# A change to a kernel

A Trainium2 kernel in raw Bass. Each change is traced through the code before it is run; then its result is given, and at the end why.

## The inputs

From the reference program:

~~~python
kernel_name = 'mk_gps_d1_gnn_r8_0a5db4'
~~~

The reference program's inputs, by name, type and shape:

~~~text
x: float32 [1250, 1024]
src: int32 [40000]
dst: int32 [40000]
L0_gnn_W_self0: float32 [1024, 1024]
L0_gnn_W_neigh0: float32 [1024, 1024]
L0_gnn_b0: float32 [1024]
L0_gnn_W_self1: float32 [1024, 1024]
L0_gnn_W_neigh1: float32 [1024, 1024]
L0_gnn_b1: float32 [1024]
L0_mix_Wq: float32 [1024, 1024]
L0_mix_Wk: float32 [1024, 1024]
L0_mix_Wv: float32 [1024, 1024]
L0_mix_proj: float32 [1024, 256]
L0_ffn_Wq: float32 [4, 1024, 1024]
L0_ffn_bq: float32 [4, 1024]
L0_ffn_Wk: float32 [4, 1024, 1024]
L0_ffn_bk: float32 [4, 1024]
L0_ffn_Wv: float32 [4, 1024, 1024]
L0_ffn_bv: float32 [4, 1024]
L0_ffn_Wg1: float32 [1024, 128]
L0_ffn_bg1: float32 [128]
L0_ffn_Wg2: float32 [128, 4]
L0_ffn_bg2: float32 [4]
L0_ffn_Wo: float32 [1024, 1024]
L0_ffn_bo: float32 [1024]
~~~

## The kernel

This version passes the check below. Parts that the changes do not touch are left out, as marked.

~~~python
import concourse.bass as bass
from concourse import mybir
from contextlib import ExitStack
class Count:
    def __init__(self):
        self.n, self.turn, self.per = 0, None, 0
    def add(self):
        self.n += 1
        return self.n if self.turn is None else self.turn * self.per + self.n
    def enter(self, turn, per):
        self.turn, self.per, self.start = turn, per, self.n
    def leave(self, turns):
        assert self.n - self.start == self.per, (self.n - self.start, self.per)
# ... lines 14 to 20 stand in the diff
    u32 = mybir.dt.uint32
    ALU, ACT, AX = mybir.AluOpType, mybir.ActivationFunctionType, mybir.AxisListType
    ds = bass.ds
    R, D = x.shape
    T = 125
    NT = R // T
    KB = D // 128
# ... lines 28 to 32 left out
    PF_ = proj.shape[1]
    PB = PF_ // 128
    DW = 32
    NW = -(-R // DW)
    AW = NW * DW
    KW = NT * DW
    NE = fWq.shape[0]
    H, HD = 16, 64
    WQ = 256
# ... lines 42 to 47 stand in the diff
    assert R == NT * T and E == ET * T and ET == NG * GE and NW % 2 == 0
    ctx = ExitStack()
    with ctx:
        def sb(name, shape, dt=f32):
            return ctx.enter_context(nc.sbuf_tensor(name, shape, dt))
        def sem(name):
            return ctx.enter_context(nc.semaphore(name))
        ident = sb("ident", [128, 128])
        ones = sb("ones", [128, 128])
        onesr = sb("onesr", [128, 2], f32r)
        b0c = sb("b0c", [128, KB])
        deginvB = sb("deginvB", [128, R])
        deginv = sb("deginv", [T, NT])
        degmax = sb("degmax", [1, 2])
        slow = sb("slow", [1, 1], i32)
        st6 = sb("st6", [T, 2, 6])
# ... lines 64 to 70 stand in the diff
        gidx = sb("gidx", [1, 8], u32)
        gidxf = sb("gidxf", [1, 8])
        hid = sb("hid", [128, 1])
# ... lines 74 to 81 stand in the diff
        arena = sb("arena", [128, ARENA // 4])
        def at(name, shape, dt, offset):
            return nc.alloc_sbuf_tensor_at(name, shape, dt, offset=base_at + offset)
        XTh = at("XTh", [128, KB, R], f32r, 0)
        XTl = at("XTl", [128, KB, R], f32r, 40000)
        o = 80000
        Wst = at("Wst", [128, 2, KB // 2, WQ], f32, o)
        o += 8192
        Wh = [at(f"Wh{i}", [128, KB, WQ], f32r, o + 8192 * i) for i in range(2)]
        Wl = [at(f"Wl{i}", [128, KB, WQ], f32r, o + 16384 + 8192 * i) for i in range(2)]
        o += 32768
        G0 = o
# ... lines 94 to 139 left out
        ot2 = [at(f"ot2{c}", [128, 4, CM], f32, G0 + 16384 + 6720 * c) for c in range(2)]
# ... lines 141 to 147 left out
        b2 = at("b2", [T, 2, D], f32, G0 + 10048)
        x2s = at("x2s", [T, 2, D], f32, G0 + 18240)
        x2n = at("x2n", [T, 2, D], f32, G0 + 26432)
        V0 = G0 + 40960
        y1h = at("y1h", [T, NT, D], f32r, V0)
        wg1 = at("wg1", [128, KB, 128], f32, G0 + 34816)
        wg2 = at("wg2", [128, NE], f32, G0 + 38912)
        bgr = at("bgr", [1, 8], f32, G0 + 38944)
# ... lines 156 to 169 stand in the diff
        ps = ctx.enter_context(nc.psum_tensor("ps", [128, 8 * 512], f32))
        def bank(i, p=128, n=512, c=0):
            return ps[0:p, 512 * i + c:512 * i + c + n]
# ... lines 173 to 179 stand in the diff
        for name, m in zip(names, tiles):
            N[name], HI[name], STORED[name] = n, h, st
            n += m
# ... lines 183 to 189 stand in the diff
        SIZE = dict(zip(names, tiles))
        def slot_free(ph, u, i):
            k = ORDER.index(ph)
            before = 0 if k == 0 else N[ORDER[k - 1]] + SIZE[ORDER[k - 1]] * (3 + u) // 4
            same = N[ph] + SIZE[ph] * (1 + u) // 4
            if isinstance(i, int):
# ... lines 196 to 213 left out
        s_acc = sem("s_acc")
        s_hi = sem("s_hi")
        s_done = sem("s_done")
        s_st = [sem(f"s_st{k}") for k in range(4)]
        s_dve = sem("s_dve")
# ... lines 219 to 237 left out
        s_T = sem("s_T")
        s_Thi = sem("s_Thi")
        s_Tlo = sem("s_Tlo")
# ... lines 241 to 262 left out
        s_b2 = [sem(f"s_b2{k}") for k in range(2)]
        s_x2 = [sem(f"s_x2{k}") for k in range(2)]
        s_x2n = sem("s_x2n")
        s_pool = sem("s_pool")
# ... lines 267 to 281 stand in the diff
        xt = x.rearrange("(t p) c -> t p c", p=T)
        def wait_apart(eng, sem_, value):
            eng.wait_ge(sem_, value)
            if not isinstance(value, int):
                eng.sem_inc(s_passed, 1)
        @block.sync
        def _(sp):
            for k in range(4):
                sp.sem_inc(s_st[k], 16)
# ... lines 291 to 299 left out
            sp.wait_ge(s_acc, N["KV"])
# ... lines 301 to 311 left out
            def store_cols(ph, outs, tb, per_quarter_blocks=2):
                with sp.Fori(0, 2) as i:
                    for j in range(12):
                        u, b, c = j // 6, j // 3 % 2, j % 3
                        c0, cn = CH[c]
                        slot = (N[ph] + j) % 4
                        sp.wait_ge(s_done, i * 12 + (4 + N[ph] + j + 1))
                        for o_, t_ in zip(outs, tb):
                            dst_ = o_[ds(i * 512 + (2 * u + b) * 128, 128), c0:c0 + cn]
                            sp.dma_start(dst_, t_[:, slot, 0:cn]).then_inc(s_st[slot], 16)
            def store_rows(ph, outs, tb):
                with sp.Fori(0, 2) as i:
                    for j in range(2 * NT):
                        u, t = j // NT, j % NT
                        slot = (N[ph] + j) % 4
                        sp.wait_ge(s_done, i * (2 * NT) + (4 + N[ph] + j + 1))
                        for o_, t_ in zip(outs, tb):
                            sp.dma_start(o_[t * T:(t + 1) * T, ds(i * 512 + u * WQ, WQ)], t_[0:T, slot, 0:WQ])\
                              .then_inc(s_st[slot], 16)
            def stored(ph_next):
                for k in range(4):
                    sp.wait_ge(s_st[k], STORED[ph_next])
# ... lines 334 to 368 left out
            for t in range(NT + 1):
                if t < NT:
                    if t >= 2:
                        sp.wait_ge(s_acc, N["X2"] + 2 * (t - 1))
                    sp.dma_start(adt[t % 2][:, :, :].bitcast(f32), adv[:, :, t * T:(t + 1) * T])\
                      .then_inc(s_at[t % 2], 16)
                    if t >= 2:
                        sp.wait_ge(s_done, 4 + N["X2"] + 2 * (t - 1))
                    sp.dma_start(b2[:, t % 2, :], base[t * T:(t + 1) * T, :]).then_inc(s_b2[t % 2], 16)
                if t >= 1:
                    sp.wait_ge(s_done, 4 + N["X2"] + 2 * t)
                    sp.dma_start(x2d[(t - 1) * T:t * T, :], x2s[:, (t - 1) % 2, :]).then_inc(s_x2[(t - 1) % 2], 16)
# ... lines 381 to 385 left out
                        sp.dma_start(bg1c[:, :], bg1.rearrange("(p a) -> p a", a=1)).then_inc(s_gw, 16)
            sp.wait_ge(s_acc, N["Q"])
            for k_, b_ in enumerate((fbq, fbk, fbv)):
# ... lines 389 to 409 stand in the diff
                sp.wait_ge(s_st[k], ST_END)
            sp.wait_ge(s_x2[0], 16 * (NT // 2))
            sp.wait_ge(s_x2[1], 16 * (NT // 2))
# ... lines 413 to 418 stand in the diff
            g.affine_select(out=ident[:, :], in_=ident[:, :], compare_op=ALU.not_equal, fill=1.0,
                            base=0, pattern=[[-1, 128]], channel_multiplier=1).then_inc(s_const, 1)
            imp = dict(allow_small_or_imprecise_dtypes=True)
            g.iota(iot[:, :], pattern=[[1, KW]], base=0, channel_multiplier=0, **imp).then_inc(s_const, 1)
            g.iota(tk[:, :], pattern=[[KW, NW]], base=0, channel_multiplier=0, **imp).then_inc(s_const, 1)
            g.iota(iotw[:, :], pattern=[[1, NW]], base=0, channel_multiplier=0, **imp).then_inc(s_const, 1)
            g.iota(iot4[:, :], pattern=[[1, NE]], base=0, channel_multiplier=0, **imp).then_inc(s_const, 1)
            g.iota(pcol[:, 0:1], pattern=[[0, 1]], base=NG, channel_multiplier=-1, **imp).then_inc(s_const, 1)
            g.iota(pcol[:, 1:2], pattern=[[0, 1]], base=1, channel_multiplier=1, **imp).then_inc(s_const, 1)
# ... lines 428 to 433 left out
            def cols_(i, u):
                c0 = i * 512 + u * WQ
# ... lines 436 to 480 left out
            g.wait_ge(s_gate, 1)
# ... lines 482 to 490 left out
            for q in range(12):
                for kh in range(2):
                    g.wait_ge(s_comb, 2 * q + kh + 1)
                    if kh == 0:
                        g.wait_ge(s_acc, slot_free("QKV"[q // 4], q % 2, q % 4 // 2))
                    gp[0] += 1
                    split_half(wst2[:, kh, 0, :, :], q % 2, kh, gp[0])
# ... lines 498 to 508 stand in the diff
                act.wait_ge(s_act, own.add())
            def highs(ph, loops, per, dst_of, bias_of=None, p=128, cols=None, slots=0, uses=0, after=None):
                with act.Fori(0, loops) as i:
                    for j in range(per):
                        slot = (N[ph] + j) % 4
                        n_ = cols(j)
                        wait_apart(act, s_acc, i * per + (N[ph] + j + 1))
                        if uses:
                            wait_apart(act, s_st[slot], i * (uses * per // 4) + (STORED[ph] + uses * (j // 4)))
                        b_ = bias_of(i, j) if bias_of else 0.0
                        act.activation(dst_of(i, j).bitcast(f32r) if uses else dst_of(i, j), bank(slot, p, n_),
                                       ACT.Identity if bias_of else ACT.Copy, bias=b_).then_inc(s_hi, 1)
                        if after:
                            after(i, j)
# ... lines 523 to 526 left out
            def transposed_hi(t, m):
                for b in range(2):
                    act.wait_ge(s_T, m(b))
                    act.copy(XTh[:, 4 * b:4 * b + 4, t], bank(4 + b, 128, 4 * T).rearrange("p (k n) -> p k n", n=T))\
                       .then_inc(s_Thi, 1)
# ... lines 532 to 568 left out
            for j in range(PB * 3):
                c0, cn = CH[j % 3]
# ... lines 571 to 593 left out
            with act.Fori(0, 2) as i:
                for j in range(12):
                    slot, cn = (N["S0"] + j) % 4, CH[j % 3][1]
                    wait_apart(act, s_acc, i * 12 + (N["S0"] + j + 1))
                    wait_apart(act, s_st[slot], i * 48 + (STORED["S0"] + 16 * (j // 4)))
                    act.copy(ot1[0][:, slot, 0:cn], bank(slot, 128, cn)).then_inc(s_done, 1)
                    window_out(act.snap(i * 12 + (2 * len(WIN_Y0) + j)), j % 2)
            for m in range(3 * KB):
                c0, cn = CH[m % 3]
                act.wait_ge(s_zt, m + 1)
                act.copy(XTh[:, m // 3, c0:c0 + cn], zt[:, m % 2, 0:cn]).then_inc(s_hh, 1)
            act.wait_ge(s_adj, 16)
            highs("Y1", 2, 2 * NT, lambda i, j: ot2[0][0:T, (N["Y1"] + j) % 4, 0:WQ], p=T, cols=lambda j: WQ, uses=32)
            with act.Fori(0, 2) as i:
                for j in range(2 * NT):
                    slot, u, t = (N["S1"] + j) % 4, j // NT, j % NT
                    act.wait_ge(s_done, i * (2 * NT) + (N["S1"] + j + 1))
                    act.dma_start(bs[:, slot, :], base[t * T:(t + 1) * T, ds(i * 512 + u * WQ, WQ)])\
                       .then_inc(s_bs[slot], 16)
            for t in range(NT):
                transposed_hi(slice(t * T, (t + 1) * T), lambda b: 2 * (NT + t) + b + 1)
            act.wait_ge(s_gmm, 1)
            act.wait_ge(s_gw, 16 * 4)
            act.activation(hid[:, :], bank(6, 128, 1), ACT.Relu, bias=bg1c[:, 0:1]).then_inc(s_ghid, 1)
            act.wait_ge(s_pool, 2)
            act.activation(gate[:, 33:34], gate[:, 32:33], ACT.Exp).then_inc(s_ghid, 1)
            for k in range(2):
# ... lines 621 to 642 stand in the diff
                    act.wait_ge(s_done, i * (2 * NT) + (N["O"] + j + 1))
                    act.dma_start(x2r[:, slot, :], x2d[t * T:(t + 1) * T, ds(i * 512 + u * WQ, WQ)])\
                       .then_inc(s_x2r[slot], 16)
        @block.vector
# ... lines 647 to 653 stand in the diff
                dve.wait_ge(s_dve, own.add())
            def flat(a):
                return a.rearrange("p a n -> p (a n)")
# ... lines 657 to 661 left out
            v_.tensor_copy(sf, raw[:, 0, :]).then_inc(s_dve, 1); own.add()
            v_.tensor_copy(df, raw[:, 1, :]).then_inc(s_dve, 1); own.add()
# ... lines 664 to 668 left out
            v_.scalar_tensor_tensor(slf, bf_, -float(T), sf, ALU.mult, ALU.add).then_inc(s_idx, 1)
            order(v_.scalar_tensor_tensor(kf, bf_, float(DW), df, ALU.mult, ALU.add))
            v_.scalar_tensor_tensor(kf, hf, float(KW - DW), kf, ALU.mult, ALU.add).then_inc(s_idx, 1)
# ... lines 672 to 715 left out
            def lows(ph, loops, per, hi_of, lo_of, bias_of=None, p=128, cols=None, before=None, own=None,
                     own_per=0):
                with dve.Fori(0, loops) as i:
                    if own:
                        own.enter(i, own_per)
                    for j in range(per):
                        if before:
                            before(i, j)
                        slot = (N[ph] + j) % 4
# ... lines 725 to 733 left out
            def normalise(src_, dst_, done, keep=None):
                for c in range(2):
                    v_.bn_stats(st6[:, c, :], src_[:, 512 * c:512 * c + 512]).then_inc(s_dve, 1)
                    last = own.add()
# ... lines 738 to 754 left out
            def transposed_lo(t, m, sums=None):
                for b in range(2):
                    dve.wait_ge(s_Thi, m(b))
                    a = bank(4 + b, 128, 4 * T).rearrange("p (k n) -> p k n", n=T)
                    if sums is not None:
                        v_.tensor_reduce(pooled[:, sums, 4 * b:4 * b + 4], a, AX.X, ALU.add).then_inc(s_dve, 1)
                        own.add()
                    v_.tensor_sub(XTl[:, 4 * b:4 * b + 4, t], a, XTh[:, 4 * b:4 * b + 4, t].bitcast(f32))\
                      .then_inc(s_Tlo, 1)
# ... lines 764 to 807 left out
            for j in range(PB * 3):
                c0, cn = CH[j % 3]
# ... lines 810 to 821 left out
                    v_.tensor_sub(kvl[:, b, j * WQ:(j + 1) * WQ], bank((N["KV"] + m) % 4, 128, WQ),
                                  kvh[:, b, j * WQ:(j + 1) * WQ].bitcast(f32)).then_inc(s_done, 1)
# ... lines 824 to 856 left out
            for m in range(3 * KB):
                c0, cn = CH[m % 3]
# ... lines 859 to 868 left out
            with dve.Fori(0, 2) as i:
                for j in range(2 * NT):
                    slot = (N["S1"] + j) % 4
# ... lines 872 to 892 left out
            dve.wait_ge(s_dve, own.n)
            order(v_.tensor_reduce(pool8[:, :], pooled[:, :, :].rearrange("p t k -> p k t"), AX.X, ALU.add))
            v_.tensor_scalar(pool8[:, :], pool8[:, :], 1.0 / R, None, ALU.mult).then_inc(s_pool, 1)
# ... lines 896 to 904 left out
            order(v_.tensor_scalar(gate[:, 34:35], gate[:, 33:34], 1.0, None, ALU.add))
            order(v_.reciprocal(gate[:, 40:41], gate[:, 34:35]))
            order(v_.tensor_mul(gate[:, 41:42], gate[:, 33:34], gate[:, 40:41]))
            for e in range(2):
                order(v_.tensor_scalar(gate[:, 44 + 4 * e:48 + 4 * e], iot4[:, :], gidxf[:, e:e + 1],
                                       gate[:, 40 + e:41 + e], ALU.is_equal, ALU.mult))
            v_.tensor_add(gate[:, 52:56], gate[:, 44:48], gate[:, 48:52]).then_inc(s_pool, 1)
            dve.wait_ge(s_gmm, 3)
# ... lines 913 to 921 stand in the diff
                order(v_.tensor_scalar(sa, sa, wsel[:, 0:1], None, ALU.mult))
                v_.scalar_tensor_tensor(sa, sb_, wsel[:, 1:2], sa, ALU.mult, ALU.add).then_inc(s_comb, 1)
            dve.wait_ge(s_gate, 1)
            for kh in range(2):
                combine(0, kh, 0)
            for a, ph in enumerate(("Q", "K")):
                def next_quarter(i, j):
                    if j % 6 in (1, 2):
# ... lines 930 to 984 stand in the diff
                for j in range(2 * NT):
                    slot, u, t = (N["O"] + j) % 4, j // NT, j % NT
                    dve.wait_ge(s_acc, i * (2 * NT) + (N["O"] + j + 1))
                    dve.wait_ge(s_x2r[slot], i * 80 + 16 * (j // 4 + 1))
                    dve.wait_ge(s_st[slot], i * 80 + (STORED["O"] + 16 * (j // 4)))
                    order(v_.tensor_add(ot[:, slot, :], bank(slot, T, WQ), x2r[:, slot, :]))
                    v_.tensor_add(ot[:, slot, :], ot[:, slot, :], boB[:, ds(i * 512 + u * WQ, WQ)]).then_inc(s_done, 1)
            own.leave(2)
# ... lines 993 to 998 stand in the diff
                mm(dst_, ah, bh, start=start, stop=False)
                mm(dst_, ah, bl, start=False, stop=False)
                return mm(dst_, al, bh, start=False, stop=stop)
            def wait_weights(i, ph, u):
                pe.wait_ge(s_wready, i * 4 + (2 * (WRDY[ph] + u + 1) + 2))
            def weights_stationary(ph, bh, bl, chunks, after=None):
                per = 4 * len(chunks)
                with pe.Fori(0, 2) as i:
                    for u in range(2):
                        wait_weights(i, ph, u)
                        for b in range(2):
                            for c, (c0, cn) in enumerate(chunks):
                                j = (2 * u + b) * len(chunks) + c
                                slot = (N[ph] + j) % 4
                                pe.wait_ge(s_done, i * per + (N[ph] + j + 1))
# ... lines 1014 to 1017 left out
                                ins.then_inc(s_acc, 1)
                                if after:
                                    after(i, j)
            def weights_moving(ph, ah, al, rows, count, after=None):
                per = 2 * count
                with pe.Fori(0, 2) as i:
                    for u in range(2):
                        wait_weights(i, ph, u)
                        for t in range(count):
                            j = u * count + t
                            slot = (N[ph] + j) % 4
# ... lines 1029 to 1066 left out
            def transposes(src_, sem_):
                for b in range(2):
                    for k in range(4):
                        c0 = (4 * b + k) * 128
                        ins = tr(bank(4 + b, 128, T, k * T), src_[:, c0:c0 + 128], ident[0:T, 0:T])
                    ins.then_inc(sem_, 1)
# ... lines 1073 to 1091 left out
            for t in range(1, NT + 2):
# ... lines 1093 to 1100 left out
                if t >= 2:
# ... lines 1102 to 1104 left out
                    for k in range(KB):
                        dst_ = bank(k // 2, 128, PF_, PF_ * (k % 2))
# ... lines 1107 to 1118 left out
            for j in range(PB * 3):
                n_ = N["QP"] + j
                c0, cn = CH[j % 3]
# ... lines 1122 to 1131 left out
            for j in range(4):
                pe.wait_ge(s_wv, 16 * (j + 1))
                for b in range(4):
                    if j:
                        pe.wait_ge(s_wtlo, 4 * (j - 1) + b + 1)
                    for k in range(2):
                        for e in range(2):
                            c0 = (2 * b + k) * 128
# ... lines 1140 to 1152 left out
            for t in range(NT):
                rows = slice(t * T, (t + 1) * T)
# ... lines 1155 to 1210 left out
            def aggregate_rows(fast):
                for t in range(NT + 1):
                    if t < NT:
                        pe.wait_ge(s_at[t % 2], 16 * (t // 2 + 1))
                        for c in range(2):
                            n_ = N["X2"] + 2 * t + c
                            cols = slice(512 * c, 512 * c + 512)
# ... lines 1218 to 1221 left out
                            ins.then_inc(s_acc, 1)
                    if t:
                        pe.wait_ge(s_x2n, t)
                        if t > 1:
                            pe.wait_ge(s_Tlo, 2 * (NT + t - 1))
# ... lines 1227 to 1233 left out
            for k in range(KB):
                ins = mm(bank(6, 128, 1), wg1[:, k, :], pool8[:, k:k + 1], start=k == 0, stop=k == KB - 1)
            ins.then_inc(s_gmm, 1)
            pe.wait_ge(s_ghid, 1)
            mm(bank(7, 1, NE), hid[:, :], wg2[:, :], start=True, stop=True).then_inc(s_gmm, 1)
            pe.wait_ge(s_pool, 3)
            mm(bank(6, NE, 128), gate[:, 52:56], ones[0:1, :], start=True, stop=True)
            mm(bank(7, 128, 2), ones[0:1, :], gate[:, 40:42], start=True, stop=True).then_inc(s_gmm, 1)
# ... lines 1242 to 1250 stand in the diff
            pe.wait_ge(s_gate, 2)
# ... lines 1252 to 1309 stand in the diff
        'L0_ffn_bk', 'L0_ffn_Wv', 'L0_ffn_bv', 'L0_ffn_Wg1', 'L0_ffn_bg1', 'L0_ffn_Wg2', 'L0_ffn_bg2', 'L0_ffn_Wo',
        'L0_ffn_bo']
# ... lines 1312 to 1318 stand in the diff
    import concourse.bacc as _bacc
    from concourse import mybir as _mybir
    from concourse.bass_utils import run_bass_kernel_spmd as _run
# ... lines 1322 to 1336 left out
~~~

## The check

Each version is built for the chip and then run in the instruction-level simulator with its race detector on. The run must end, and the outputs must be finite and agree with the reference within bounds. A version can fail by a data race, a semaphore race, a deadlock, NaN or inf, wrong values, a read of memory that it has not written, or a refusal by the build. The simulator fills memory that was never written with NaN and refuses most reads of bytes that still belong to an earlier tile. The race detector takes semaphore waits and drains, with what follows from them, as order. Queue order serves between TensorE's matmuls and transposes, except in the row-tile case below; on another engine it does not order a compute instruction's write after an earlier compute instruction's read, whatever the distance. It also counts as data races, when nothing orders them, two engines on one PSUM bank and 32-partition quadrant, reads included; two matmuls from different row tiles of one tiling mode into one bank and quadrant; and two Pool instructions in which different Q7 cores both read or both write the same 16 partitions, the cores being counted from each operand's start partition. A wait on an engine's compute instruction covers its earlier compute instructions. Most reads of SBUF or PSUM bytes last written under another tensor's name are refused, padding included.

## Change 1, to the kernel above

~~~diff
--- before.py
+++ after.py
@@ -14,7 +14,7 @@
         self.turn, self.n = None, self.start + self.per * turns
 def gps_layer_kernel(nc, x, src, dst, W_self0, W_neigh0, b0, W_self1, W_neigh1, b1,
                      mWq, mWk, mWv, proj, fWq, fbq, fWk, fbk, fWv, fbv, Wg1, bg1, Wg2, bg2,
-                     Wo, bo, out, adj, base, y0hi, y0lo, s0T, y1hi, y1lo, x2d, qhi, qlo, khi, klo,
+                     Wo, bo, out, adj, base, y0hi, y0lo, s0T, y1hi, y1lo, x2d, qhi, qlo, khi, klo, vhi, vlo,
                      degrow):
     f32, f32r = mybir.dt.float32, mybir.dt.float32r
     bf16, f16, i32 = mybir.dt.bfloat16, mybir.dt.float16, mybir.dt.int32
@@ -42,6 +42,10 @@
     NQ = D // WQ
     CH = [(0, 418), (418, 416), (834, 416)]
     CM = CH[0][1]
+    HB = 4
+    UN = 3 * NT
+    LAG = 3
+    MG = [(0, 4), (4, 8), (8, NT)]
     SCH = [(0, 512), (512, 512), (1024, R - 1024)]
     SCALE = 0.125
     FAST_MAX = 4096.0
@@ -64,7 +68,7 @@
         mv = sb("mv", [T, 8])
         stat = sb("stat", [T, NT, 2])
         zcol = sb("zcol", [T, 2])
-        qkb = sb("qkb", [128, 2 * KB])
+        qkvb = sb("qkvb", [128, 3 * KB])
         pooled = sb("pooled", [128, NT, KB])
         pool8 = sb("pool8", [128, KB])
         gate = sb("gate", [1, 64])
@@ -74,8 +78,7 @@
         wsel = sb("wsel", [128, 2])
         w4 = sb("w4", [NE, 128])
         iot4 = sb("iot4", [1, NE])
-        att_m = sb("att_m", [T, 2, 4])
-        att_r = sb("att_r", [T, 2, 2])
+        att_m = sb("att_m", [T, 2])
         ARENA = 203136
         base_at = nc.sbuf_base
         base_at += -base_at % 32
@@ -156,14 +159,19 @@
         bg1c = at("bg1c", [128, 1], f32, G0 + 38976)
         wst2 = at("wst2", [128, 2, 2, KB // 2, WQ], f32, G0)
         b3 = at("b3", [NE, 3, D], f32, V0)
-        bvB = at("bvB", [T, D], f32, G0 + 30720)
-        v = at("v", [T, NT, D], f32, V0)
-        QS = [at(f"QS{i}", [128, R], f32r, 5024 * i) for i in range(2)]
-        KH = [at(f"KH{i}", [128, R], f32r, 10048 + 5024 * i) for i in range(2)]
-        KL = [at(f"KL{i}", [128, R], f32r, 20096 + 5024 * i) for i in range(2)]
-        Pt = [at(f"Pt{i}", [T, R], f32, 30144 + 5024 * i) for i in range(2)]
-        PT = [at(f"PT{i}", [T, NT, T], f32, 40192 + 5024 * i) for i in range(2)]
-        ao = at("ao", [T, NT, D], f32, G0)
+        QK0 = [80000, 80000 + 20096, G0, G0 + 20096]
+        KH = [at(f"KH{i}", [128, R], f32r, QK0[i]) for i in range(HB)]
+        QS = [at(f"QS{i}", [128, R], f32r, QK0[i] + 5024) for i in range(HB)]
+        KM = [at(f"KM{i}", [HD + 2, R], f32r, QK0[i] + 10048) for i in range(HB)]
+        QM = [at(f"QM{i}", [HD + 2, R], f32r, QK0[i] + 15072) for i in range(HB)]
+        VS = [at(f"VS{i}", [T, NT, 2 * HD], f32r, V0 + 5120 * i) for i in range(2)]
+        VL = [at(f"VL{i}", [T, NT, HD], f32r, V0 + 10240 + 2560 * i) for i in range(2)]
+        EX = [at(f"EX{i}", [T, CM], f32, V0 + 15360 + 1696 * i) for i in range(3)]
+        EH = [at(f"EH{i}", [T, CM], f32r, V0 + 20448 + 1696 * i) for i in range(4)]
+        EL = [at(f"EL{i}", [T, CM], f32r, V0 + 27232 + 1696 * i) for i in range(4)]
+        RB = at("RB", [HD, CM], f32, V0 + 34016)
+        OB = [at(f"OB{i}", [128, CM], f32, V0 + 35712 + 1696 * i) for i in range(2)]
+        MB = at("MB", [T, 2, HD + 2], f32r, V0 + 39104)
         x2r = at("x2r", [T, 4, WQ], f32, V0)
         ot = at("ot", [T, 4, WQ], f32, V0 + 4096)
         boB = at("boB", [T, D], f32, V0 + 8192)
@@ -173,7 +181,7 @@
         names = ["Mq", "Mk", "GT", "QP", "KV", "NUM", "Y0", "S0", "HT", "Y1", "S1", "X2", "Q", "K", "V", "O"]
         tiles = [KB, KB, 4, PB * 3, 4 * PB, 2 * NT, 4 * NT, 3 * KB, 3 * KB, 4 * NT, 4 * NT, 2 * NT, 3 * KB, 3 * KB,
                  4 * NT, 4 * NT]
-        split = {"Mq", "Mk", "GT", "KV", "Y0", "Y1", "Q", "K"}
+        split = {"Mq", "Mk", "GT", "KV", "Y0", "Y1", "Q", "K", "V"}
         N, HI, STORED = {}, {}, {}
         n = h = 0
         st = 16
@@ -183,7 +191,7 @@
             h += m if name in split else 0
             if name in ("S0", "S1", "O"):
                 st += 16 * (m // 4)
-            if name in ("Y0", "Y1", "Q", "K"):
+            if name in ("Y0", "Y1", "Q", "K", "V"):
                 st += 32 * (m // 4)
         END, ST_END = n, st
         ORDER = ["Mq", "Mk", "KV", "Y0", "S0", "Y1", "S1", "Q", "K", "V", "O"]
@@ -267,15 +275,22 @@
         s_gmm = sem("s_gmm")
         s_ghid = sem("s_ghid")
         s_gate = sem("s_gate")
-        s_qk = [sem(f"s_qk{k}") for k in range(2)]
+        s_qk = [sem(f"s_qk{k}") for k in range(HB)]
+        s_v = [sem(f"s_v{k}") for k in range(2)]
+        s_fill = sem("s_fill")
         s_s = sem("s_s")
         s_mx = sem("s_mx")
-        s_exp = sem("s_exp")
-        s_pt = sem("s_pt")
-        s_ta = sem("s_ta")
-        s_tb = sem("s_tb")
+        s_mb = sem("s_mb")
+        s_mt = sem("s_mt")
+        s_mr = sem("s_mr")
+        s_sc = sem("s_sc")
+        s_eh = sem("s_eh")
+        s_ex = sem("s_ex")
+        s_el = [sem("s_el0"), sem("s_el1"), sem("s_el2")]
         s_pv = sem("s_pv")
-        s_ev = sem("s_ev")
+        s_ob = sem("s_ob")
+        s_ao = sem("s_ao")
+        s_aol = sem("s_aol")
         s_x2r = [sem(f"s_x2r{k}") for k in range(4)]
         s_bo = sem("s_bo")
         block = ctx.enter_context(nc.Block())
@@ -389,21 +404,32 @@
                 sp.dma_start(b3[:, k_, :], b_).then_inc(s_eb, 16)
             store_cols("Q", [qhi, qlo], ot2)
             store_cols("K", [khi, klo], ot2)
+            store_rows("V", [vhi, vlo], ot2)
             stored("V")
-            def head_stacks(hh, slot):
-                for d_, a_, b_ in ((QS, qhi, qlo), (KH, khi, khi), (KL, klo, klo)):
-                    sp.dma_start(d_[slot][0:HD, :].bitcast(f32), a_[ds(hh, HD), :] if not isinstance(hh, int)
-                                 else a_[hh:hh + HD, :]).then_inc(s_qk[slot], 16)
-                    sp.dma_start(d_[slot][HD:128, :].bitcast(f32), b_[ds(hh, HD), :] if not isinstance(hh, int)
-                                 else b_[hh:hh + HD, :]).then_inc(s_qk[slot], 16)
+            def load_qk(h):
+                k, rows = h % HB, slice(h * HD, (h + 1) * HD)
+                for d_, a_ in ((KH[k][0:HD], khi), (KH[k][HD:128], khi), (QS[k][0:HD], qhi), (QS[k][HD:128], qlo),
+                               (KM[k][0:HD], klo), (QM[k][0:HD], qhi)):
+                    sp.dma_start(d_.bitcast(f32), a_[rows, :]).then_inc(s_qk[k], 16)
+            def load_v(h):
+                k, cols = h % 2, slice(h * HD, (h + 1) * HD)
+                for d_, a_ in ((VS[k][:, :, 0:HD], vhi), (VL[k][:, :, :], vlo)):
+                    sp.dma_start(d_.bitcast(f32), a_.rearrange("(s p) c -> p s c", p=T)[:, :, cols])\
+                      .then_inc(s_v[k], 16)
             sp.wait_ge(s_acc, N["O"])
-            head_stacks(0, 0)
-            head_stacks(HD, 1)
-            with sp.Fori(0, H // 2 - 1) as i:
-                for u in range(2):
-                    sp.wait_ge(s_s, i * (2 * NT) + NT * (u + 1))
-                    head_stacks(sp.snap(i * 128 + (2 + u) * HD), u)
-            sp.wait_ge(s_pv, H * NT)
+            load_qk(0)
+            load_qk(1)
+            stored("O")
+            load_v(0)
+            load_v(1)
+            load_qk(2)
+            load_qk(3)
+            for h in range(1, H - 1):
+                sp.wait_ge(s_pv, 4 + UN * h)
+                load_v(h + 1)
+                if h + 3 < H:
+                    load_qk(h + 3)
+            sp.wait_ge(s_pv, 4 + H * UN)
             sp.dma_start(boB[:, :], bo.partition_broadcast(T)).then_inc(s_bo, 16)
             store_rows("O", [out], [ot])
             for k in range(4):
@@ -413,6 +439,7 @@
         @block.gpsimd
         def _(g):
             g.sem_inc(s_wready, 2)
+            g.sem_inc(s_el[1], 2)
             g.memset(ident[:, :], 0.0).then_inc(s_gp, 1)
             g.memset(ones[:, :], 1.0).then_inc(s_const, 1)
             g.wait_ge(s_gp, 1)
@@ -498,11 +525,35 @@
                     if q < 11:
                         g.wait_ge(s_wready, 2 * WRDY["Q"] + 2 + 2 * q + kh + 1)
                         expert_load(q + 1, kh)
+            g.wait_ge(s_acc, N["O"])
+            for k in range(4):
+                g.wait_ge(s_st[k], STORED["O"])
+            for k in range(HB):
+                g.memset(KM[k][HD:HD + 2, :].bitcast(f32), 1.0).then_inc(s_fill, 1)
+                g.wait_ge(s_fill, k + 1)
+            for k in range(2):
+                g.memset(VS[k][:, :, HD:2 * HD].bitcast(f32), 1.0).then_inc(s_fill, 1)
+                g.wait_ge(s_fill, HB + k + 1)
+            g.memset(MB[:, :, 0:HD].bitcast(f32), 0.0).then_inc(s_fill, 1)
+            def odd_lows(i, hh):
+                for q in range(UN):
+                    n = hh * UN + q
+                    if q % 2:
+                        cn = CH[q // NT][1]
+                        wait_apart(g, s_ex, i * (HB * UN) + (n + 1 + 2))
+                        g.tensor_sub(EL[n % 4][:, 0:cn], EX[n % 3][:, 0:cn], EH[n % 4][:, 0:cn].bitcast(f32))\
+                         .then_inc(s_el[1], 1)
+            with g.Fori(0, H // HB - 1) as i:
+                for hh in range(HB):
+                    odd_lows(i, hh)
+            for hh in range(HB - 1):
+                odd_lows(H // HB - 1, hh)
+            g.wait_ge(s_pv, 4 + UN * (H - 2))
             quarters("O", Wo, 24)
         @block.scalar
         def _(act):
             act.sem_inc(s_winev, 2)
-            act.sem_inc(s_ta, 1)
+            act.sem_inc(s_ex, 2)
             own = Count()
             def order(ins):
                 ins.then_inc(s_act, 1)
@@ -621,22 +672,45 @@
                 act.wait_ge(s_x2[k], 16 * (NT // 2))
             for a, ph in enumerate(("Q", "K")):
                 highs(ph, 2, 12, lambda i, j: ot2[0][:, (N[ph] + j) % 4, 0:CH[j % 3][1]],
-                      bias_of=lambda i, j: qkb[:, ds(i * 4 + (KB * a + j // 3), 1)], cols=lambda j: CH[j % 3][1], uses=32)
-            def exps(m, i, first):
-                n = lambda k, c: i * (2 * NT * k) + (m * k + c) if not first else m * k + c
-                s = m % 2
-                act.wait_ge(s_mx, n(1, 1))
-                act.activation(Pt[s][:, :], ps[0:T, 1536 * s:1536 * s + R], ACT.Exp, bias=att_m[:, s, 2:3],
-                               scale=SCALE, accum_out=att_r[:, s, 0:1]).then_inc(s_exp, 1)
-                for c, b0_, nb in ((0, 0, 4), (2, 8, 2)):
-                    act.wait_ge(s_pt, n(3, c + 1))
-                    act.copy(PT[s][:, b0_:b0_ + nb, :], bank(6 + (3 * m + c) % 2, T, nb * T)
-                             .rearrange("p (b n) -> p b n", n=T)).then_inc(s_ta, 1)
-            with act.Fori(0, H // 2) as i:
-                for m in range(2 * NT):
-                    exps(m, i, False)
-            for t in range(NT):
-                transposed_hi(slice(t * T, (t + 1) * T), lambda b: 2 * (2 * NT + t) + b + 1)
+                      bias_of=lambda i, j: qkvb[:, ds(i * 4 + (KB * a + j // 3), 1)], cols=lambda j: CH[j % 3][1], uses=32)
+            highs("V", 2, 2 * NT, lambda i, j: ot2[0][0:T, (N["V"] + j) % 4, 0:WQ], p=T, cols=lambda j: WQ, uses=32)
+            def maxima_rows(i, h1, grp):
+                t0, t1 = MG[grp]
+                act.wait_ge(s_mt, i * (HB * NT) + (h1 * NT + t1))
+                act.copy(QM[h1 % HB][HD:HD + 2, t0 * T:t1 * T], ps[HD:HD + 2, 3584:3584 + (t1 - t0) * T])\
+                   .then_inc(s_mr, 1)
+            def output_hi(i, k):
+                h, (c0, cn) = k // 3, CH[k % 3]
+                rows = slice(HD * (h % 2), HD * (h % 2) + HD)
+                blk = i * (HB // 2) + h // 2
+                act.wait_ge(s_ob, i * (3 * HB) + (k + 1 + 2))
+                act.activation(XTh[rows, ds(blk, 1), c0:c0 + cn].rearrange("p a n -> p (a n)"), OB[k % 2][rows, 0:cn],
+                               ACT.Identity, bias=qkvb[rows, ds(blk + 2 * KB, 1)]).then_inc(s_ao, 1)
+            def heads(i, last):
+                for n in range(HB * UN):
+                    h, q = n // UN, n % UN
+                    c, j = q // NT, q % NT
+                    cn = CH[c][1]
+                    for grp in range(3):
+                        if q == 3 * (MG[grp][1] - 1) + 2 and not (last and h == HB - 1):
+                            maxima_rows(i, h + 1, grp)
+                    src_ = bank(3 + n % 2, T, cn)
+                    wait_apart(act, s_sc, i * (HB * UN) + (n + 1))
+                    act.wait_ge(s_pv, i * (HB * UN) + (n + 1))
+                    act.activation(EH[n % 4][:, 0:cn], src_, ACT.Exp, scale=SCALE).then_inc(s_eh, 1)
+                    if last and h == HB - 1 and q >= 3 and (n - 3) % 2:
+                        act.wait_ge(s_el[2], (q - 3) // 2 + 1)
+                    else:
+                        act.wait_ge(s_el[(n - 3) % 2], i * (HB * UN // 2) + ((n - 3) // 2 + 1 + 2))
+                    act.activation(EX[n % 3][:, 0:cn], src_, ACT.Exp, scale=SCALE).then_inc(s_ex, 1)
+                    if n >= 16 and n % NT == 6:
+                        output_hi(i, n // NT - 1)
+                output_hi(i, 3 * HB - 1)
+            for grp in range(3):
+                maxima_rows(0, 0, grp)
+            with act.Fori(0, H // HB - 1) as i:
+                heads(i, False)
+            heads(H // HB - 1, True)
             with act.Fori(0, 2) as i:
                 for j in range(2 * NT):
                     slot, u, t = (N["O"] + j) % 4, j // NT, j % NT
@@ -647,7 +721,8 @@
         def _(dve):
             v_ = nc.vector
             dve.sem_inc(s_done, 4)
-            dve.sem_inc(s_tb, 1)
+            dve.sem_inc(s_el[0], 2)
+            dve.sem_inc(s_ob, 2)
             own = Count()
             def order(ins):
                 ins.then_inc(s_dve, 1)
@@ -913,9 +988,7 @@
             order(v_.tensor_copy(w4[:, :], bank(6, NE, 128)))
             v_.tensor_copy(wsel[:, :], bank(7, 128, 2)).then_inc(s_gate, 1)
             dve.wait_ge(s_gmm, 4)
-            for c in range(2):
-                order(v_.tensor_copy(bvB[:, 512 * c:512 * c + 512], bank(4 + c, T, 512)))
-            v_.tensor_copy(qkb[:, :], bank(6, 128, 2 * KB)).then_inc(s_gate, 1)
+            v_.tensor_copy(qkvb[:, :], bank(6, 128, 3 * KB)).then_inc(s_gate, 1)
             def combine(q4, kh, q):
                 sa, sb_ = wst2[:, kh, 0, :, :], wst2[:, kh, 1, :, :]
                 dve.wait_ge(s_we[kh], q4 * 32 + 32 * (q + 1))
@@ -930,55 +1003,68 @@
                         combine(i * 2, j % 6 - 1, 4 * a + j // 6 + 1)
                 lows(ph, 2, 12, lambda i, j: ot2[0][:, (N[ph] + j) % 4, 0:CH[j % 3][1]],
                      lambda i, j: ot2[1][:, (N[ph] + j) % 4, 0:CH[j % 3][1]].bitcast(f32r),
-                     bias_of=lambda i, j: qkb[:, ds(i * 4 + (KB * a + j // 3), 1)], cols=lambda j: CH[j % 3][1],
+                     bias_of=lambda i, j: qkvb[:, ds(i * 4 + (KB * a + j // 3), 1)], cols=lambda j: CH[j % 3][1],
                      before=next_quarter, own=own, own_per=4)
             for q in range(4):
                 for t in range(NT):
                     if t in (1, 2) and q < 3:
                         combine(0, t - 1, 8 + q + 1)
                     j = q * NT + t
-                    dve.wait_ge(s_acc, N["V"] + j + 1)
-                    v_.tensor_add(v[:, t, q * WQ:(q + 1) * WQ], bank((N["V"] + j) % 4, T, WQ),
-                                  bvB[:, q * WQ:(q + 1) * WQ]).then_inc(s_done, 1)
-            def top(m, val):
-                s = m % 2
-                dve.wait_ge(s_s, val(1, 1))
-                v_.tensor_reduce(att_m[:, s, 0:1], ps[0:T, 1536 * s:1536 * s + 1024], AX.X, ALU.max).then_inc(s_dve, 1)
-                return own.add()
-            def rest(m):
-                s = m % 2
-                order(v_.tensor_reduce(att_m[:, s, 1:2], ps[0:T, 1536 * s + 1024:1536 * s + R], AX.X, ALU.max))
-                v_.tensor_scalar(att_m[:, s, 2:3], att_m[:, s, 0:1], att_m[:, s, 1:2], -SCALE, ALU.max, ALU.mult)\
+                    slot = (N["V"] + j) % 4
+                    dve.wait_ge(s_hi, HI["V"] + j + 1)
+                    v_.tensor_sub(ot2[1][0:T, slot, 0:WQ].bitcast(f32r), bank(slot, T, WQ), ot2[0][0:T, slot, 0:WQ])\
+                      .then_inc(s_done, 1)
+            def maxima(i, m, first_bank=0):
+                n = i * (HB * NT) + m
+                dve.wait_ge(s_s, n + 1)
+                v_.tensor_reduce(att_m[:, m % 2:m % 2 + 1], ps[0:T, 512 * first_bank:512 * first_bank + R], AX.X, ALU.max)\
                   .then_inc(s_mx, 1)
-            def step(m, i, ahead):
-                s = m % 2
-                def val(k, c, m_=m):
-                    return m_ * k + c + 7 * 2 * NT * k if i is None else i * (2 * NT * k) + (m_ * k + c)
-                dve.wait_ge(s_pt, val(3, 2))
-                v_.tensor_copy(PT[s][:, 4:8, :], bank(6 + (3 * m + 1) % 2, T, 4 * T).rearrange("p (b n) -> p b n", n=T))\
-                  .then_inc(s_tb, 1)
-                if ahead:
-                    top(m, lambda k, c: val(k, c, m + 2))
-                dve.wait_ge(s_pv, val(1, 1))
-                order(v_.reciprocal(att_r[:, s, 1:2], att_r[:, s, 0:1]))
-                hcol = (14 + m // NT) * HD if i is None else None
-                dst_ = ao[:, m % NT, hcol:hcol + HD] if i is None else ao[:, m % NT, ds(i * 128 + (m // NT) * HD, HD)]
-                v_.tensor_scalar(dst_, ps[0:T, 1536 * s + 1280:1536 * s + 1280 + HD], att_r[:, s, 1:2], None, ALU.mult)\
-                  .then_inc(s_ev, 1)
-                if ahead:
-                    rest(m)
-            for m in range(2):
-                top(m, lambda k, c: m + 1)
-                rest(m)
-            with dve.Fori(0, H // 2 - 1) as i:
-                own.enter(i, 3 * 2 * NT)
-                for m in range(2 * NT):
-                    step(m, i, True)
-            own.leave(H // 2 - 1)
-            for m in range(2 * NT):
-                step(m, None, m + 2 < 2 * NT)
+                dve.wait_ge(s_mx, n + 1)
+                if m >= 2:
+                    dve.wait_ge(s_mt, n - 1)
+                order(v_.tensor_scalar(MB[:, m % 2, HD:HD + 1], att_m[:, m % 2:m % 2 + 1], -1.0, None, ALU.mult))
+                v_.scalar_tensor_tensor(MB[:, m % 2, HD + 1:HD + 2], att_m[:, m % 2:m % 2 + 1], -1.0,
+                                        MB[:, m % 2, HD:HD + 1].bitcast(f32), ALU.mult, ALU.subtract).then_inc(s_mb, 1)
+            def output(i, k):
+                h, cn = k // 3, CH[k % 3][1]
+                rows = slice(HD * (h % 2), HD * (h % 2) + HD)
+                dve.wait_ge(s_pv, i * (HB * UN) + (NT * (k + 1) + 4))
+                order(v_.reciprocal(RB[:, 0:cn], ps[HD:128, 2560 + 512 * (k % 2):2560 + 512 * (k % 2) + cn]))
+                v_.tensor_mul(OB[k % 2][rows, 0:cn], bank(5 + k % 2, HD, cn), RB[:, 0:cn]).then_inc(s_ob, 1)
+            def output_lo(i, k):
+                h, (c0, cn) = k // 3, CH[k % 3]
+                rows = slice(HD * (h % 2), HD * (h % 2) + HD)
+                blk = i * (HB // 2) + h // 2
+                dve.wait_ge(s_ao, i * (3 * HB) + (k + 1))
+                v_.scalar_tensor_tensor(XTl[rows, ds(blk, 1), c0:c0 + cn].rearrange("p a n -> p (a n)"),
+                                        OB[k % 2][rows, 0:cn], qkvb[rows, ds(blk + 2 * KB, 1)],
+                                        XTh[rows, ds(blk, 1), c0:c0 + cn].rearrange("p a n -> p (a n)").bitcast(f32),
+                                        ALU.add, ALU.subtract).then_inc(s_aol, 1)
+            def heads(i, last):
+                for n in range(HB * UN):
+                    h, q = n // UN, n % UN
+                    cn = CH[q // NT][1]
+                    last_head = last and h == HB - 1
+                    if q % 3 == 0 and not last_head:
+                        maxima(i, (h + 1) * NT + q // 3)
+                    if n % 2 == 0 or last_head:
+                        dve.wait_ge(s_ex, i * (HB * UN) + (n + 1 + 2))
+                        v_.tensor_sub(EL[n % 4][:, 0:cn], EX[n % 3][:, 0:cn], EH[n % 4][:, 0:cn].bitcast(f32))\
+                          .then_inc(s_el[2 * (n % 2)], 1)
+                    if n % NT == 9 + LAG - NT and n >= NT:
+                        output(i, n // NT - 1)
+                    if n % NT == 6 and n >= 16:
+                        output_lo(i, n // NT - 1)
+                output(i, 3 * HB - 1)
+                output_lo(i, 3 * HB - 1)
+            dve.wait_ge(s_fill, HB + 3)
             for t in range(NT):
-                transposed_lo(slice(t * T, (t + 1) * T), lambda b: 2 * (2 * NT + t) + b + 1)
+                maxima(0, t, 3 * (t % 2))
+            with dve.Fori(0, H // HB - 1) as i:
+                own.enter(i, HB * (NT + 3))
+                heads(i, False)
+            own.leave(H // HB - 1)
+            heads(H // HB - 1, True)
             dve.wait_ge(s_bo, 16)
             with dve.Fori(0, 2) as i:
                 own.enter(i, 2 * NT)
@@ -993,6 +1079,7 @@
         @block.tensor
         def _(pe):
             mm, tr = nc.tensor.matmul, nc.tensor.transpose
+            pe.sem_inc(s_pv, 4)
             pe.sem_inc(s_ohfree, RING // GE)
             pe.wait_ge(s_const, 10)
             def three(dst_, ah, al, bh, bl, start, stop):
@@ -1242,9 +1329,7 @@
             pe.wait_ge(s_gate, 1)
             pe.wait_ge(s_eb, 16 * 3)
             pe.wait_ge(s_Tlo, 4 * NT)
-            for c in range(2):
-                mm(bank(4 + c, T, 512), w4[:, 0:T], b3[:, 2, 512 * c:512 * c + 512], start=True, stop=True)
-            for a in range(2):
+            for a in range(3):
                 for k in range(KB):
                     ins = mm(bank(6, 128, 1, a * KB + k), b3[:, a, k * 128:(k + 1) * 128], w4[:, 0:1], start=True, stop=True)
             ins.then_inc(s_gmm, 1)
@@ -1252,58 +1337,77 @@
             weights_stationary("Q", XTh, XTl, CH)
             weights_stationary("K", XTh, XTl, CH)
             weights_moving("V", XTh, XTl, T, NT)
-            def scores(m, u):
-                s, t = m % 2, m % NT
+            def query_scores(i, m, first_bank=0):
+                n, t, k = i * (HB * NT) + m, m % NT, m // NT % HB
+                if m:
+                    if first_bank == 0 or m >= 2:
+                        pe.wait_ge(s_mx, n if m >= NT else m - 1)
+                if t == 0:
+                    pe.wait_ge(s_qk[k], i * 96 + 96 * (m // NT // HB + 1))
                 for c0, cn in SCH:
-                    dst_ = ps[0:T, 1536 * s + c0:1536 * s + c0 + cn]
-                    q_ = QS[u][:, t * T:(t + 1) * T]
-                    mm(dst_, q_, KH[u][:, c0:c0 + cn], start=True, stop=False)
-                    ins = mm(dst_, q_, KL[u][:, c0:c0 + cn], start=False, stop=True)
+                    dst_ = ps[0:T, 512 * first_bank + c0:512 * first_bank + c0 + cn]
+                    mm(dst_, QS[k][:, t * T:(t + 1) * T], KH[k][:, c0:c0 + cn], start=True, stop=False)
+                    ins = mm(dst_, QS[k][0:HD, t * T:(t + 1) * T], KM[k][0:HD, c0:c0 + cn], start=False, stop=True)
                 ins.then_inc(s_s, 1)
-            def step(m, i):
-                s = m % 2
-                def val(k, c):
-                    return m * k + c + 7 * 2 * NT * k if i is None else i * (2 * NT * k) + (m * k + c)
-                for c, b0_, nb in ((0, 0, 4), (1, 4, 4), (2, 8, 2)):
-                    if c == 0:
-                        pe.wait_ge(s_exp, val(1, 1))
-                        pe.wait_ge(s_tb, val(1, 1))
-                    else:
-                        pe.wait_ge(s_ta, val(2, c))
-                    for b in range(nb):
-                        ins = tr(bank(6 + (3 * m + c) % 2, T, T, b * T), Pt[s][:, (b0_ + b) * T:(b0_ + b + 1) * T],
-                                 ident[0:T, 0:T])
-                    ins.then_inc(s_pt, 1)
-                if i is not None or m + 2 < 2 * NT:
-                    if m + 2 == NT:
-                        pe.wait_ge(s_qk[1], i * 96 + 96 if i is not None else 96 * (H // 2))
-                    if m + 2 == 2 * NT:
-                        pe.wait_ge(s_qk[0], i * 96 + 192)
-                    scores(m + 2, (m + 2) // NT % 2)
-                pe.wait_ge(s_ta, val(2, 3))
-                pe.wait_ge(s_tb, val(1, 2))
-                hc = (14 + m // NT) * HD
-                for b in range(NT):
-                    v_in = v[:, b, hc:hc + HD] if i is None else v[:, b, ds(i * 128 + (m // NT) * HD, HD)]
-                    ins = mm(ps[0:T, 1536 * s + 1280:1536 * s + 1280 + HD], PT[s][:, b, :], v_in,
-                             start=b == 0, stop=b == NT - 1)
-                ins.then_inc(s_pv, 1)
+            def maxima_row(i, m):
+                t = m % NT
+                grp = [t in range(a, b) for a, b in MG].index(True)
+                pe.wait_ge(s_mb, i * (HB * NT) + (m + 1))
+                if t == MG[grp][0] and m:
+                    pe.wait_ge(s_mr, i * (3 * HB) + (m // NT * 3 + grp))
+                tr(bank(7, HD + 2, T, (t - MG[grp][0]) * T), MB[:, m % 2, :].bitcast(f32), ident[0:T, 0:T])\
+                    .then_inc(s_mt, 1)
+            def key_scores(i, n):
+                k, q = n // UN, n % UN
+                (c0, cn), j = CH[q // NT], q % NT
+                keys = slice(j * T, (j + 1) * T)
+                if q == 0:
+                    pe.wait_ge(s_mr, i * (3 * HB) + 3 * (k + 1))
+                pe.wait_ge(s_ex, i * (HB * UN) + (n + 1))
+                mm(bank(3 + n % 2, T, cn), KH[k][:, keys], QS[k][:, c0:c0 + cn], start=True, stop=False)
+                mm(bank(3 + n % 2, T, cn), KM[k][:, keys], QM[k][:, c0:c0 + cn], start=False, stop=True)\
+                    .then_inc(s_sc, 1)
+            def values(i, n, last):
+                h, q = n // UN, n % UN
+                cn, j = CH[q // NT][1], q % NT
+                chunk = 3 * h + q // NT
+                out_ = 5 + chunk % 2
+                if q == 0:
+                    pe.wait_ge(s_v[h % 2], i * (16 * HB) + 32 * (h // 2 + 1))
+                if j == 0:
+                    pe.wait_ge(s_ob, i * (3 * HB) + (chunk + 1))
+                pe.wait_ge(s_eh, i * (HB * UN) + (n + 1))
+                mm(bank(out_, 128, cn), VS[h % 2][:, j, :], EH[n % 4][:, 0:cn], start=j == 0, stop=False)
+                mm(bank(out_, HD, cn), VL[h % 2][:, j, :], EH[n % 4][:, 0:cn], start=False, stop=False)
+                if last and h == HB - 1 and n % 2:
+                    pe.wait_ge(s_el[2], q // 2 + 1)
+                else:
+                    pe.wait_ge(s_el[n % 2], i * (HB * UN // 2) + (n // 2 + 1 + 2))
+                mm(bank(out_, 128, cn), VS[h % 2][:, j, :], EL[n % 4][:, 0:cn], start=False, stop=j == NT - 1)\
+                    .then_inc(s_pv, 1)
+            def heads(i, last):
+                for n in range(HB * UN + LAG):
+                    h, q = n // UN, n % UN
+                    ahead = not (last and h == HB - 1) and n < HB * UN
+                    if q % 3 == 0 and ahead:
+                        query_scores(i, (h + 1) * NT + q // 3)
+                    if n < HB * UN:
+                        key_scores(i, n)
+                    if n >= LAG:
+                        values(i, n - LAG, last)
+                    if q % 3 == 1 and ahead:
+                        maxima_row(i, (h + 1) * NT + q // 3)
             pe.wait_ge(s_done, 4 + N["O"])
-            pe.wait_ge(s_qk[0], 96)
-            scores(0, 0)
-            scores(1, 0)
-            with pe.Fori(0, H // 2 - 1) as i:
-                for m in range(2 * NT):
-                    step(m, i)
-            for m in range(2 * NT):
-                step(m, None)
+            pe.wait_ge(s_fill, HB + 3)
             for t in range(NT):
-                if t == 0:
-                    pe.wait_ge(s_ev, H * NT)
-                else:
-                    pe.wait_ge(s_Tlo, 2 * (2 * NT + t))
-                transposes(ao[:, t, :], s_T)
-            pe.wait_ge(s_Tlo, 6 * NT)
+                query_scores(0, t, 3 * (t % 2))
+                if t:
+                    maxima_row(0, t - 1)
+            maxima_row(0, NT - 1)
+            with pe.Fori(0, H // HB - 1) as i:
+                heads(i, False)
+            heads(H // HB - 1, True)
+            pe.wait_ge(s_aol, 3 * H)
             weights_moving("O", XTh, XTl, T, NT)
 _INS = ['x', 'src', 'dst', 'L0_gnn_W_self0', 'L0_gnn_W_neigh0', 'L0_gnn_b0', 'L0_gnn_W_self1', 'L0_gnn_W_neigh1',
         'L0_gnn_b1', 'L0_mix_Wq', 'L0_mix_Wk', 'L0_mix_Wv', 'L0_mix_proj', 'L0_ffn_Wq', 'L0_ffn_bq', 'L0_ffn_Wk',
@@ -1312,7 +1416,7 @@
 _OUTS = [((1250, 1024), 'float32')]
 _SCRATCH = [("adj", (1250, 1280)), ("base", (1250, 1024)), ("y0hi", (1250, 1024)), ("y0lo", (1250, 1024)),
             ("s0T", (1024, 1250)), ("y1hi", (1250, 1024)), ("y1lo", (1250, 1024)), ("x2d", (1250, 1024)),
-            ("qhi", (1024, 1250)), ("qlo", (1024, 1250)), ("khi", (1024, 1250)), ("klo", (1024, 1250)),
+            ("qhi", (1024, 1250)), ("qlo", (1024, 1250)), ("khi", (1024, 1250)), ("klo", (1024, 1250)), ("vhi", (1250, 1024)), ("vlo", (1250, 1024)),
             ("degrow", (1250,))]
 def kernel(**inputs):
     import numpy as _np
~~~

### Trace

**Step 1, hunks in order.**
- Signature and `_SCRATCH`: `vhi`, `vlo` appear after `klo` in both.
- Constants: `HB=4`, `UN=30`, `LAG=3`, `MG=[(0,4),(4,8),(8,10)]`.
- Small tiles: `qkvb` replaces `qkb`; `att_m` shrinks; `att_r` goes.
- Arena: `KH/QS/KM/QM` x4, `VS/VL` x2, `EX` x3, `EH/EL` x4, `RB`, `OB`, `MB`.
- V becomes a split phase, stored to DRAM through `ot2`.
- Semaphores: `s_qk` x4, `s_v`, `s_fill`, the `s_m*` group, `s_sc/s_eh/s_ex/s_el`, `s_ob/s_ao/s_aol`.
- SP: V stores and head loads. Pool: fills, odd lows. ACT: rows, exponentials, output highs. DVE: maxima, even lows, outputs. PE: both score products, maxima transposes, values.

**Step 2, space.** `G0` = 80000+8192+32768 = 120960 and `V0` = 161920. Each QK set takes 4 x 5024 = 20096 bytes: 80000..100096..120192, then `G0`..`G0+40192`, below `V0` = `G0+40960`. From `V0`: VS to 10240, VL to 15360, EX to 20448, EH to 27232, EL to 34016, RB to 35712, OB to 39104, MB (528 bytes) to 39632. The end is 201552, under 203136. Outside the arena `qkvb` grows by 32 bytes, and the `att_m`/`att_r` change gives back 40, so the total does not grow.

**Step 3, V phase.** `highs("V", 2, 20, uses=32)` waits `s_st[slot] >= i*160 + STORED["V"] + 32*(j//4)`. Five tiles per slot per turn at 32 give 160. DVE waits `s_hi >= HI["V"]+j+1` before writing `ot2[1]`, so ACT's store wait covers it. `st` now grows by 320 for V, and `STORED["O"]` follows. `stored("V")` is called after the V stores. No V store of a slot can be issued before ACT has seen that slot's K stores, so the wait keeps its meaning.

**Step 4, head loads.** Sets 0 and 1 overlay the V weights, and SP waits `s_acc >= N["O"]`. Sets 2 and 3 overlay `wst2` and `ot2`; `stored("O")` comes first. Pool's fills wait on both as well. `load_qk(h+3)` waits `s_pv >= 4+30h`, meaning heads 0..h-1 are finished, and its slot is (h-1)%4. For h=1 it loads head 4 into slot 0. PE waits for it with i=0, m=40: `s_qk[0] >= 192`, two loads of 96. `load_v(h+1)` uses slot (h-1)%2; PE waits `i*64+32*(h//2+1)`, two loads per slot per turn. Both agree.

**Step 5, who writes the odd rows?** KM rows 64:66 get 1.0 from Pool, QM rows 64:66 come from ACT over 0..1250 in three groups, VS columns 64:128 get 1.0, and MB columns 0:64 get 0. That is 4+2+1 = 7 increments against `s_fill >= HB+3` = 7 on PE and DVE. DMA writes only rows 0:64 or columns 0:64, so the fills survive every reload.

**Step 6, maxima.** The prologue alternates banks 0-2 and 3-5. PE m=2 waits `s_mx >= 1`; in the loop m=10 waits `s_mx >= 10`. DVE waits `s_s >= n+1`. Is the reduce's overwrite of `att_m[m%2]` ordered after the m-2 reads? PE issues `maxima_row(m-2)`, which waits `s_mb`, before `query_scores(m)`, so `s_s` closes it. MB reuse has `s_mt >= n-1`, i.e. row n-2 transposed. Bank 7 holds at most 500 columns; the first row of each group waits `s_mr`: 3 at m=10, 15 at i=1, matching 3+12 copies.

**Step 7, does bank 3 or 5 collide at loop entry?** `maxima(0,9)` reads banks 3-5. `key_scores(0)` waits `s_mr >= 3`, which follows all ten maxima, and bank 5 is written later by the same PE queue. Afterwards banks 0-2, 3-4, 5-6 and 7 have separate uses.

**Step 8, exponential pipeline.** `s_ex` starts at 2; `key_scores(n)` waits n+1, so EX(n-2) has left bank 3+n%2. EH(n) waits `s_pv >= n+1`, so values(n-4) is done with start value 4. EX(n) waits the low of n-3: n=0 asks `s_el[1] >= 1`, n=1 `s_el[0] >= 2`, n=3 `s_el[0] >= 3`. At i=1, n=0 it asks `s_el[1] >= 61`, and n=117 gave 2+59. EL(n) waits `s_ex(n)`, which follows the `s_pv` wait, closing reuse of EL against PE. In the last head Pool has given 2+180+45 = 227 and ACT at n=92 asks 227; odd lows then come from DVE through `s_el[2]`, asked from 1 by both ACT (q=4) and PE (q=1).

**Step 9, outputs.** DVE runs `output(k)` at n=12,22,..,112 and the last after the loop: 12 per turn. `own`: 40 maxima + 12 outputs = 52 = `HB*(NT+3)`. PE at a chunk start waits `s_ob >= chunk+1`, i.e. chunk-2 evacuated. RB in the last head has no maxima between uses; `output_lo(k-1)` waits `s_ao(k-1)`, which follows `s_ob(k-1)`, and that covers the multiply reading RB. For OB, ACT's read of k-2 is seen through `s_ao`, and DVE's own `output_lo(k-2)` is covered by the wait after `order(reciprocal)`.

**Step 10, could it lock?** ACT copies the rows of group 0 at q=11, after PE's row 3 at q=10. PE's row 4 at q=13 needs that copy, and PE's `key_scores(13)` needs only EX(11), which ACT issues after it. Group 2 is copied at q=29 and PE asks at the next q=0. DVE's `output(0)` at n=12 needs values(9), issued at PE step 12, needing EL(9) from Pool. At a turn's end PE drains n=120..122 before the next turn. No cycle appears.

**Step 11, arithmetic.** Key scores add khi·qhi + khi·qlo + klo·qhi + ones·(−max high, −max low). VS·EH + VL·EH + VS·EL puts the numerator in rows 0:64 and the sum in 64:128. The v bias is added after division, from `qkvb` column blk+16, filled by `for a in range(3)`. Head 4i+h maps to block 2i+h//2 and rows 64*(h%2), the channel order O needs.

**Step 12, legality.** Matmuls write at most 512 columns. `tensor_mul` has one PSUM and one SBUF input; the Trainium skill's PSUM page allows one PSUM tensor input on VectorE. Pool touches only SBUF. K=64 and K=66 operands all start at partition 0, so no second row tile arises at another position. Start partitions are 0 or 64.

**Step 13, tail.** Pool's O weights overlay sets 0 and 1, last used by heads 12 and 13; it waits `s_pv >= 4+30*14`. `quarters` itself is left out. `boB` waits for all 480 values; the first `x2r` load follows ACT's last `output_hi`, which implies them. PE waits `s_aol >= 48` = 12 x 4 before O.

**Step 14, weighing.** No printed line yields a fault. The riskiest new access is Pool's weight write over KH/QS/KM/QM of heads 12 and 13, closed by `g.wait_ge(s_pv, 4 + UN * (H - 2))`. Residual doubt sits in builder rules for f32r operands and in mixed 128/64-row products. The forecast is a pass.

Verdict before the run: it passes the check (chance of passing: 79 in 100).

### Result

The version passed the check.

## Why change 1 passed

A near version failed with a data race:

~~~text
RaceCondition: Single-core race (core 0)
WRITE(att_m) without proper synchronization with prior op READ(att_m) which is DVE instruction #1643, but this WRITE is only synchronized with DVE instructions through #1642.
Prior Instruction I-11402 : DVE TensorScalarPtr wait:S[s_dve]>=547 out=[dt.float32r@MB_159_set+65:[[132, 125], [1, 1]]] in=[dt.float32@att_m_set:[[2, 125], [1, 1]], -1, dt.float32@MB_159_set+64:[[132, 125], [1, 1]]] op0=AluOpType.mult reverse0=False op1=AluOpType.subtract reverse1=False apply_transpose=False is_tensor_scalar_addr=False is_scalar_tensor_tensor=True is_tensor_tensor_scan=False negate_second_output=False  update:S[s_mb]++1
[cut]
~~~

From that version to this one:

~~~diff
--- before.py
+++ after.py
@@ -1018,11 +1018,11 @@
                 n = i * (HB * NT) + m
                 dve.wait_ge(s_s, n + 1)
-                v_.tensor_reduce(att_m[:, 0:1], ps[0:T, 512 * first_bank:512 * first_bank + R], AX.X, ALU.max)\
+                v_.tensor_reduce(att_m[:, m % 2:m % 2 + 1], ps[0:T, 512 * first_bank:512 * first_bank + R], AX.X, ALU.max)\
                   .then_inc(s_mx, 1)
                 dve.wait_ge(s_mx, n + 1)
                 if m >= 2:
                     dve.wait_ge(s_mt, n - 1)
-                order(v_.tensor_scalar(MB[:, m % 2, HD:HD + 1], att_m[:, 0:1], -1.0, None, ALU.mult))
-                v_.scalar_tensor_tensor(MB[:, m % 2, HD + 1:HD + 2], att_m[:, 0:1], -1.0,
+                order(v_.tensor_scalar(MB[:, m % 2, HD:HD + 1], att_m[:, m % 2:m % 2 + 1], -1.0, None, ALU.mult))
+                v_.scalar_tensor_tensor(MB[:, m % 2, HD + 1:HD + 2], att_m[:, m % 2:m % 2 + 1], -1.0,
                                         MB[:, m % 2, HD:HD + 1].bitcast(f32), ALU.mult, ALU.subtract).then_inc(s_mb, 1)
             def output(i, k):
~~~

The weak spot is `maxima`. Its `tensor_reduce` writes `att_m` while an earlier `scalar_tensor_tensor` on the same engine may still be reading it. The check states that queue order outside TensorE does not order a write after an earlier read.

The near version kept every maximum in `att_m[:, 0:1]`. The message names the reader: the op writing `MB` column 65 and incrementing `s_mb`. The late write is ordered only through #1642, one instruction before reader #1643. The writer's id is cut; it is likely the next row's reduce in the prologue. There PE runs `query_scores(0, t, ...)` before `maxima_row(0, t - 1)`. So `s_s` for row t proves only that `s_mb` reached row t-2.

This version writes column `m % 2`, last read by row m-2. PE passes `pe.wait_ge(s_mb, ...)` for row m-2 before it issues the scores of row m, and DVE's `dve.wait_ge(s_s, n + 1)` inherits that order. The read of row m-1 is in the other column.

Inside `heads`, `maxima_row` of row m-1 already precedes `query_scores` of row m, so one column would be ordered there (not run separately). The deciding rule comes from the check and the message; the wait chain comes from the code.

On a chip. No chip run of this version is shown, and a pass in the simulator leaves that open.

The trace in hindsight. The forecast was right. Step 6 decided it: it asked whether the overwrite of `att_m[m%2]` is ordered after the reads of row m-2, and closed that through `maxima_row(m-2)`, `s_mb` and `s_s`. It did not say that this order reaches only row m-2 in the prologue, which is why two columns are needed. Recounts agree, among them the arena end 201552, 7 fills, 227 on `s_el[1]`, 52 `own` increments per turn and 48 on `s_aol`. Step 13 rests partly on `quarters`, whose body is left out. The pass settles, for the simulator and build, step 14's doubts about f32r operands and mixed 128/64-row products.

To carry over. When a small statistic tile on VectorE is reused per row, find the wait that covers its last reader, and count separately in prologue and loop how many rows behind that wait reaches; without a nearer wait or an explicit drain, the tile needs enough columns for that distance.
